# A change to a kernel

A Trainium2 kernel in raw Bass. Each change is traced through the code before it is run; then its result is given, and at the end why.

## The inputs

From the reference program:

~~~python
kernel_name = 'mk_conv_preact_d4_conv_nhwc768_r4_536b5c'
~~~

The reference program's inputs, by name, type and shape:

~~~text
x: float32 [1, 16, 16, 192]
L0_conv_qkv_w: float32 [192, 576]
L0_conv_qkv_b: float32 [576]
L0_conv_proj_w: float32 [192, 192]
L0_conv_proj_b: float32 [192]
L0_conv_rel_pos_h: float32 [31, 16]
L0_conv_rel_pos_w: float32 [31, 16]
L1_conv_wq: float32 [192, 192]
L1_conv_bq: float32 [192]
L1_conv_wk: float32 [192, 192]
L1_conv_bk: float32 [192]
L1_conv_wv: float32 [192, 192]
L1_conv_bv: float32 [192]
L1_conv_wo: float32 [192, 192]
L1_conv_bo: float32 [192]
L1_conv_attn_biases: float32 [12, 2]
L1_conv_ln1_g: float32 [192]
L1_conv_ln1_b: float32 [192]
L1_conv_ln3_g: float32 [192]
L1_conv_ln3_b: float32 [192]
L1_conv_w1: float32 [192, 768]
L1_conv_b1: float32 [768]
L1_conv_w2: float32 [768, 192]
L1_conv_b2: float32 [192]
L2_conv_registers: float32 [16, 192]
L2_conv_qkv_w: float32 [576, 192]
L2_conv_qkv_b: float32 [576]
L2_conv_out_w: float32 [192, 192]
L2_conv_out_b: float32 [192]
L3_conv_qkv_w: float32 [576, 192]
L3_conv_qkv_b: float32 [576]
L3_conv_proj_w: float32 [192, 192]
L3_conv_proj_b: float32 [192]
L3_conv_rel_pos_h: float32 [63, 16]
L3_conv_rel_pos_w: float32 [63, 16]
~~~

## The kernel

This version passes the check below. Parts that the changes do not touch are left out, as marked.

~~~python
from contextlib import ExitStack
import numpy as np
import concourse.bass as bass
from concourse import mybir
from concourse.alu_op_type import AluOpType as ALU
ACT = mybir.ActivationFunctionType
AX = mybir.AxisListType
F32 = mybir.dt.float32
F32R = mybir.dt.float32r
BF16 = mybir.dt.bfloat16
SIDE = 16
T = SIDE * SIDE
C = 192
CC = 96
NC = C // CC
HD = 16
NH = C // HD
HPC = CC // HD
P = 128
NG = 3
GH = 4
NPR = 6
DMA_WARM = (2, 3, 3, 2)
TURNS = ((0,), (1,), (2, 3), (4, 5), (6, 7), (8, 9, 10, 11))
COPIES = ((0,), (1,), (2, 3), (4, 5), (6, 7), (8, 9), (10, 11))
TURN_OF = {h: t for t, heads in enumerate(TURNS) for h in heads}
COPY_OF = {h: c for c, heads in enumerate(COPIES) for h in heads}
REG_SLOTS = (2, 6, 10)
REL_PARTS = ((0, 0, slice(0, NG)), (0, 1, slice(0, NG)), (1, 0, slice(0, NG)), (1, 1, slice(0, 1)), (1, 1, slice(1, NG)))
AFTER_MAXIMA = (8, 9)
COPIED_AFTER = {1: 2, 2: 3, 4: 4, 6: 5, 7: 6}
NREG = 16
FF = 768
FM = FF // P
KEY0 = NREG
REG1 = KEY0 + T
KW = REG1 + 32
REACH = (SIDE // 2 + 3) * SIDE
WINDOW = NREG + REACH
GN_GROUP = C // 32
GN_EPS = 1e-5
LN_EPS = 1e-5
NREL = 2 * SIDE - 1
QK_SCALE = HD ** -0.5
MASKED = -2.0 ** 100
LAYERS = 4
REL_LAYERS = (0, 3)
PAIRED = 64 + GH
TURNED = HD // 2 * HPC
KEYS_AT = 64
PACKED = KEYS_AT + TURNED
Q2 = NG * P
BLOCKS = 7
FREE = P - BLOCKS * HD
Q_HIGH, Q_LOW, Q_AGAIN, ROW_HIGH, COL_HIGH, ROW_LOW, COL_LOW = range(BLOCKS)
VEC = {name: 2 * n for n, name in enumerate(
    [f"bk{l}" for l in range(LAYERS)] + ["bkp"]
    + [f"{v}{l}" for l in range(LAYERS) for v in ("bq", "bo")] + ["bqp", "ln1g", "ln1b", "ln3g", "ln3b", "b2"])}
HOT_HALF = NH // 2
ZERO_HEADS = NH // 2
SCALED = ("w0", "w2", "w1", "wp", "w3")
def build(nc, a, out):
    with ExitStack() as ctx:
        def sb(name, shape, dt=F32):
            return ctx.enter_context(nc.sbuf_tensor(name, shape, dt))
        def key_column(l):
            return Q2 if l in REL_LAYERS else C
        def rows_of(stack, block, first=0, last=T):
            return stack[FREE + block:P:BLOCKS, :, first:last]
        def ps(name, shape):
            return ctx.enter_context(nc.psum_tensor(name, shape, F32))
        X = sb("X", [CC, NC, T])
        XN = sb("XN", [CC, NC, T])
        FL = sb("FL", [CC, NC, T])
        MV = sb("MV", [P, 2, 2])
        ST = sb("ST", [P, 2, 6])
        TN = sb("TN", [P, 2, C])
        EPS = sb("EPS", [P, 1])
        VE = sb("VE", [P, 2])
        Y0 = sb("Y0", [P, 2])
        YN = sb("YN", [P, 2])
        QF = sb("QF", [CC, NC, T])
        KF = sb("KF", [CC, NC, T])
        QH = sb("QH", [CC, NC, T], F32R)
        QL = sb("QL", [CC, NC, T], F32R)
        KH = sb("KH", [CC, NC, T], F32R)
        KL = sb("KL", [CC, NC, T], F32R)
        QHL = sb("QHL", [P, NG, T], F32R)
        RF = {part: sb(f"RF{part}", [TURNED, NC, T]) for part in "qk"}
        ROWH = sb("ROWH", [PAIRED, NG, T], F32R)
        ROWL = sb("ROWL", [PAIRED, NG, T], F32R)
        COLH = sb("COLH", [64, NG, T], F32R)
        COLL = sb("COLL", [64, NG, T], F32R)
        QS = [sb(f"QS{i}", [P, NH, T], F32R) for i in range(2)]
        KS = sb("KS", [P, NH, KW], F32R)
        VX = sb("VX", [P, 2, NH, 32])
        VR = sb("VR", [P, NH, 32])
        PR = sb("PR", [P, NPR, 2 * T])
        PG = [sb(f"PG{i}", [P, T]) for i in range(2)]
        NM = sb("NM", [P, len(TURNS), 2, 32], F32R)
        TURNED_U = sb("TURNED_U", [P, T // 32, 32])
        TURNED_O = sb("TURNED_O", [P, T // 32, 32])
        RD = sb("RD", [P, T // 32, 1])
        O = [sb(f"O{i}", [P, T]) for i in range(NG)]
        SUMS = sb("SUMS", [CC, NC, 2])
        SQUARED = sb("SQUARED", [CC, NC, T])
        GM = sb("GM", [CC, NC, 2])
        GT = sb("GT", [CC, 6, NC])
        WQKV = [sb(f"WQKV{l}", [CC, NC, key_column(l) + 2 * C]) for l in range(LAYERS)]
        WP = sb("WP", [CC, NC, NC * PACKED])
        WO = [sb(f"WO{l}", [P, NG, C]) for l in range(LAYERS)]
        VB = sb("VB", [P, LAYERS, C])
# ... lines 113 to 115 left out
        VECS = sb("VECS", [PACKED, 2 * len(VEC)])
        QBIAS = sb("QBIAS", [P, len(REL_LAYERS), NG])
        RELT = sb("RELT", [P, 4, GH * 32])
        RELH = sb("RELH", [P, 4, GH * 32], F32R)
        RELL = sb("RELL", [P, 4, GH * 32], F32R)
        ROPE = sb("ROPE", [PACKED, 2, T])
        GAVG = sb("GAVG", [CC, CC])
        HOT = sb("HOT", [P, T])
        PCOL = sb("PCOL", [P, 3])
        ABT = sb("ABT", [P, 2, NH])
        ABH = sb("ABH", [P, 2, NH], F32R)
        ABL = sb("ABL", [P, 2, NH])
        ABS = sb("ABS", [P, 3, NH])
        REGT = sb("REGT", [CC, NC, P])
        KRF = sb("KRF", [CC, NC, NREG])
        KRH = sb("KRH", [CC, NC, NREG], F32R)
        KRL = sb("KRL", [CC, NC, NREG], F32R)
        VRB = sb("VRB", [P, C])
        WARM = sb("WARM", [P, 512], BF16)
        IDF = sb("IDF", [P, P])
        IDR = sb("IDR", [P, P], F32R)
        RINGS = [[ps(f"RING{r}{i}", [P, 512]) for i in range(2)] for r in range(2)]
        PA = ps("PA", [P, 512])
        PB = ps("PB", [P, 512])
        PC = [ps(f"PC{i}", [P, 512]) for i in range(2)]
        def y_psum(i):
            return (PA, PB)[i][0:CC, 0:T]
        def stats_psum(i):
            return (PA, PB)[i][0:CC, 0:2]
        def tokens_psum(q):
            return PC[q][:, 0:C]
        def hidden(m):
            return PR[:, m // 2, m % 2 * T:(m % 2 + 1) * T]
        RING_OF = {"q": 1, "w": 1, "vr": 1, "r": 1, "e": 1, "f": 1}
        MAXIMA = [PB, RINGS[0][1], RINGS[0][0]]
        def ring_order(l):
            found = [("q", l, 0), ("w", l, 0)] if l in REL_LAYERS else []
            found += [("vr", 1, 0)] if l == 1 else []
            for h in range(NH):
                if l == 2 and h in REG_SLOTS:
                    found.append(("r", l, h // GH))
                if h not in AFTER_MAXIMA:
                    found.append(("e", l, h))
            if l == 1:
                found += [("f", l, m) for m in range(FM // 2)]
            return found
        def readers(kind, l, i):
            return {"e": [("probs", i + 1)], "r": [("reg probs", i + 1)],
                    "f": [("hid", 2 * i + 2)], "q": [("ql", NG)], "w": [("rel l", len(REL_PARTS))], "vr": [("vr", 1)]}[kind]
        uses = [[], []]
        for l in range(LAYERS):
            for use in ring_order(l):
                uses[RING_OF[use[0]]].append(use)
        number = {use: n for ring in uses for n, use in enumerate(ring)}
        def rel_bank(l, w, b):
            if w == 0:
                return PC[b]
            return slot("w", l, 0) if b else PA
        def rel_psum(l, w, b):
            if w == 0:
                return rel_bank(l, w, b)[0:PAIRED, 0:NG * P].rearrange("p (g r x) -> p g r x", g=NG, r=2)
            return rel_bank(l, w, b)[0:64, 0:NG * P].rearrange("p (c g r) -> p g r c", c=SIDE // 2, g=NG)
        def q_psum(l, g):
            return (PA, PC[1], slot("q", l, 0))[g][:, 0:T]
        def chunk_psum(part, l, i):
            return (PC[part == "k"] if i else PA if part == "q" else PB)[0:CC, 0:T]
        def swapped_rows(part):
            return slice(KEYS_AT, PACKED) if part == "k" else slice(0, TURNED)
        def swapped_psum(i):
            return (PC[0] if i else PA)[0:PACKED, T:2 * T]
        def by_parity(tile):
            return tile.rearrange("p (m r c) -> p r m c", m=SIDE // 2, r=2)
        def in_order(tile):
            return tile.rearrange("p (r m c) -> p m r c", r=2, m=SIDE // 2)
        def rel_part(tiles, w, b):
            if w == 0:
                return tiles[0][:, :, :].rearrange("p g (r b x) -> p b g r x", r=2, b=2)[:, b]
            return tiles[1][:, :, :].rearrange("p g (r b c) -> p b g r c", r=SIDE, b=2)[:, b]
        def reach(l, k):
            if l != 2:
                return slice(0, T)
            return slice(T - REACH, T) if k else slice(0, REACH)
        def half(tile, l, k):
            n = REACH if l == 2 else T
            return tile[:, k * n:(k + 1) * n]
        def turn_bank(t):
            return PC[1] if t in (1, 3) else PA
        def exponents(l, h):
            return RINGS[0][h % 2] if h in AFTER_MAXIMA else slot("e", l, h)
        def slot(*use):
            return RINGS[RING_OF[use[0]]][number[use] % 2]
        loads = [("x", X, "xT"), ("w0", WQKV[0], "w0"), ("hot", HOT, "hot"),
# ... lines 208 to 214 left out
        names += ["ident", "eps", "backgrounds", "warm", "keys zero", "act chain", "dve chain", "pool chain", "hot rows",
                  "one rows", "zero rows", "kr psum", "kr f", "kr parts", "kr stack", "vr psum", "vr", "ab cols",
                  "ab rows", "mask rows", "k scaled", "rel hi", "rel lo", "idr", "rows clear", "stored", "hid psum", "hid", "ff psum"]
        signals = {name: {l: count for l in range(LAYERS)} for name, count in {
            "squares": NC, "gstats": NC, "ve": NC, "gm": NC, "nv": NC, "y0": NC, "xn": 2,
            "v psum": 1, "max psum": NH, "max": NH, "v": 2, "mt psum": len(TURNS), "mt": len(COPIES),
            "scores": NH, "probs": NH, "pv": NH, "o": NG, "y psum": NC}.items()}
        signals |= {name: {l: NC for l in range(LAYERS)} for name in ("kh", "kl")}
        signals |= {"q psum": {0: NG, 1: NC, 2: NC, 3: NG}, "k psum": {l: NC for l in range(LAYERS)},
                    "turned": {1: 4 * NC}, "qf": {1: NC}, "kf": {1: NC},
                    "qh": {0: NG, 1: NC, 2: NC, 3: NG}, "ql": {0: NG, 1: NC, 2: NC, 3: NG},
                    "q stack": {0: 5 * 16, 1: 3 * 16, 2: 2 * 16, 3: 5 * 16},
                    "k stack": {l: (3 if l in REL_LAYERS else 2) * 16 for l in range(LAYERS)},
                    "later heads": {l: (1 if l in REL_LAYERS else 4) * 16 for l in range(LAYERS)}}
        signals |= {"later keys": {l: 2 * 16 for l in range(LAYERS)},
                    "first rows": {0: 4 * 16, 1: 16, 2: 2 * 16, 3: 4 * 16}}
        signals |= {"x": {l: 3 * NC if l == 1 else NC for l in range(LAYERS)}, "sums": {0: 1}}
        signals |= {name: {l: count for l in REL_LAYERS} for name, count in {
            "rel psum": 4, "rel h": len(REL_PARTS), "rel l": len(REL_PARTS), "second heads": 4 * 16, "third heads": 4 * 16,
# ... lines 234 to 239 left out
        sems = {name: ctx.enter_context(nc.semaphore(name.replace(" ", "_"))) for name in names}
        def sem(name):
            return sems[name]
        def upto(name, l, count):
            return sems[name], sum(c for k, c in signals[name].items() if k < l) + count
        def loaded(eng, *what):
            for name in what:
                eng.wait_ge(sem(f"{name} loaded"), 16)
        def vec(name, i, rows=slice(0, CC)):
            return VECS[rows, VEC[name] + i:VEC[name] + i + 1]
        block = ctx.enter_context(nc.Block())
        @block.sync
        def _(sync):
            def load(wanted):
                for name, tile, src in wanted:
                    dst = tile[:, :, :] if len(tile.shape) == 3 else tile[:, :]
                    sync.dma_start(dst, a[src]).then_inc(sem(f"{name} loaded"), 16)
            load(loads)
            for l in range(LAYERS):
                def move(signal, stack, src, done, count=None):
                    sync.wait_ge(*upto(signal, l, count or signals[signal][l]))
                    sync.dma_start(stack.bitcast(F32), src.bitcast(F32)).then_inc(sem(done), 16)
# ... lines 262 to 273 left out
                def move_group(signal, block, src, g, count):
                    move(signal, rows_of(queries, block)[:, g * GH:(g + 1) * GH], src[:, g, :],
                         ("q stack", "second heads", "third heads")[g], count)
                def high_queries(g):
                    for block in (Q_AGAIN, Q_HIGH):
                        move_group("qh", block, QHL[0:64], g, g + 1)
                def low_queries(g):
                    move_group("ql", Q_LOW, QHL[64:128], g, g + 1)
# ... lines 282 to 288 left out
                def row_terms(g):
                    for name, block, src in (("rel h", ROW_HIGH, ROWH), ("rel l", ROW_LOW, ROWL))[:2 if g else 1]:
                        for r in range(2):
                            places = slice(r * P, (r + 1) * P)
                            first = 0 if r else GH
                            move(name, rows_of(queries, block)[:, g * GH:(g + 1) * GH, places], src[first:first + 64, g, places],
                                 ("q stack", "second heads", "third heads")[g], 2)
# ... lines 296 to 306 left out
        def _(pool):
# ... lines 308 to 320 left out
            def background(n, tile, value):
                g.memset(tile, value).then_inc(sem("backgrounds"), 1)
                pool.wait_ge(sem("backgrounds"), n)
# ... lines 324 to 331 left out
            def scale_keys(name, w, first=C):
                loaded(pool, name)
                g.tensor_scalar(w[:, :, first:first + C], w[:, :, first:first + C], QK_SCALE, None, ALU.mult)\
                    .then_inc(sem("k scaled"), 1)
                pool.wait_ge(sem("k scaled"), 2 + SCALED.index(name))
# ... lines 337 to 339 left out
            def move_first_rows(l):
                if l == 2:
                    pool.wait_ge(*upto("ql", l, 1))
                    pool.dma_start(rows_of(QS[l % 2], Q_LOW)[:, 0:HPC].bitcast(F32), QL[:, 0, :].bitcast(F32))\
                        .then_inc(sem("first rows"), 16)
                pool.wait_ge(*upto("kh", l, 1))
                pool.dma_start(rows_of(KS, Q_LOW, KEY0, REG1)[:, 0:HPC].bitcast(F32), KH[:, 0, :].bitcast(F32))\
                    .then_inc(sem("first rows"), 16)
            def move_column_terms(l, g, done):
                heads = slice(g * GH, (g + 1) * GH)
                for name, block, src in (("rel h", COL_HIGH, COLH), ("rel l", COL_LOW, COLL)):
                    pool.wait_ge(*upto(name, l, 5 if g else 4))
                    pool.dma_start(rows_of(QS[l % 2], block)[:, heads].bitcast(F32), src[:, g, :].bitcast(F32))\
                        .then_inc(sem(done), 16)
            for l in range(LAYERS):
# ... lines 355 to 357 left out
                if l in REL_LAYERS:
                    for group, done in ((1, "second queries"), (2, "third queries")):
                        heads = slice(group * GH, (group + 1) * GH)
                        pool.wait_ge(*upto("qh", l, group + 1))
                        for block in (Q_AGAIN, Q_HIGH):
                            pool.dma_start(rows_of(QS[l % 2], block)[:, heads].bitcast(F32), QHL[0:64, group, :].bitcast(F32))\
                                .then_inc(sem(done), 16)
                        pool.wait_ge(*upto("ql", l, group + 1))
                        pool.dma_start(rows_of(QS[l % 2], Q_LOW)[:, heads].bitcast(F32), QHL[64:128, group, :].bitcast(F32))\
                            .then_inc(sem(done), 16)
                    pool.wait_ge(*upto("rel l", l, 2))
                    for r in range(2):
                        places = slice(r * P, (r + 1) * P)
# ... lines 371 to 377 left out
                if l == 0:
                    background(4, VR[:, :, :], 0.0)
                    loaded(pool, "abt", "pcol", "hot")
                    g.tensor_scalar(ABH[:, :, :], ABT[:, :, :], 1.0, None, ALU.mult).then_inc(sem("ab cols"), 1)
                    pool.wait_ge(sem("ab cols"), 1)
                    g.tensor_tensor(ABL[:, :, :], ABT[:, :, :], ABH[:, :, :].bitcast(F32), ALU.subtract).then_inc(sem("ab cols"), 1)
                    g.tensor_scalar(ABS[:, 0:2, :], ABH[:, :, :].bitcast(F32), PCOL[:, 0:1], None, ALU.mult).then_inc(sem("ab cols"), 1)
                    pool.wait_ge(sem("ab cols"), 3)
                    g.tensor_scalar(ABL[:, :, :], ABL[:, :, :], PCOL[:, 1:2], None, ALU.mult).then_inc(sem("ab cols"), 1)
                    pool.wait_ge(sem("ab cols"), 4)
                    g.tensor_tensor(ABS[:, 0:2, :], ABS[:, 0:2, :], ABL[:, :, :], ALU.add).then_inc(sem("ab cols"), 1)
                    pool.wait_ge(sem("ab cols"), 5)
                    g.tensor_tensor(ABS[:, 2, :], ABS[:, 0, :], ABS[:, 1, :], ALU.subtract).then_inc(sem("ab cols"), 1)
                    pool.wait_ge(sem("ab cols"), 6)
                    for h in range(NH):
                        g.tensor_scalar(QS[1][:, h, :], HOT[:, :], ABS[:, 2, h:h + 1], ABS[:, 1, h:h + 1], ALU.mult, ALU.add).then_inc(sem("ab rows"), 1)
                        pool.wait_ge(sem("ab rows"), h + 1)
                    scale_keys("w2", WQKV[2])
# ... lines 396 to 400 left out
                        if m < NC - 1:
                            ins.then_inc(sem("pool chain"), 1)
                            pool.wait_ge(sem("pool chain"), 2)
                    ins.then_inc(sem("k scaled"), 1)
                    pool.wait_ge(sem("k scaled"), 2 + SCALED.index("wp"))
                    scale_keys("w3", WQKV[3], Q2)
                if l == 1:
                    pool.wait_ge(sem("ab rows"), NH)
                    move_first_rows(1)
                    pool.wait_ge(sem("turned"), 6)
                    g.tensor_tensor(QF[0:TURNED, 1, :], QF[0:TURNED, 1, :], RF["q"][:, 1, :], ALU.add).then_inc(sem("qf"), 1)
                    pool.wait_ge(*upto("qh", 1, 2))
                    g.tensor_tensor(QL[:, 1, :], QF[:, 1, :], QH[:, 1, :].bitcast(F32), ALU.subtract).then_inc(sem("ql"), 1)
                    pool.wait_ge(*upto("scores", 0, NH))
                    pool.wait_ge(sem("kr parts"), 2)
                    for col in (0, REG1):
                        for block, src in ((Q_HIGH, KRH), (Q_LOW, KRH), (Q_AGAIN, KRL)):
                            for i in range(NC):
                                pool.dma_start(rows_of(KS, block, col, col + NREG)[:, i * HPC:(i + 1) * HPC], src[:, i, :])\
# ... lines 420 to 424 left out
        def _(act):
            n = [0]
            def link(ins):
                n[0] += 1
                ins.then_inc(sem("act chain"), 1)
                act.wait_ge(sem("act chain"), n[0])
            A = nc.scalar.activation
            def rel_parts():
                loaded(act, "relt")
                A(RELH[:, :, :], RELT[:, :, :], ACT.Copy).then_inc(sem("rel hi"), 1)
            def hot_rows():
                loaded(act, "hot")
                A(KS[:, 0:HOT_HALF, KEY0:REG1], HOT[:, None, :].to_broadcast([P, HOT_HALF, T]), ACT.Copy)\
                    .then_inc(sem("hot rows"), 1)
            def register_keys():
                act.wait_ge(sem("kr psum"), 1)
                for i in range(NC):
                    A(KRF[:, i, :], RINGS[0][1][0:CC, i * NREG:(i + 1) * NREG], ACT.Identity,
                      bias=vec("bk2", i)).then_inc(sem("kr f"), 1)
            def squares(l):
                if l == 0:
                    loaded(act, "x")
                for i in range(NC):
                    if l:
                        act.wait_ge(*upto("x", l - 1, signals["x"][l - 1] - NC + i + 1))
                    A(SQUARED[:, i, :], X[:, i, :], ACT.Square, accum_out=SUMS[:, i, 1:2]).then_inc(sem("squares"), 1)
            def rsqrt_gn(l):
                if l == 0:
                    act.wait_ge(sem("eps"), 1)
                for i in range(NC):
                    act.wait_ge(*upto("ve", l, i + 1))
                    link(A(GT[:, 1, i:i + 1], GT[:, 0, i:i + 1], ACT.Ln, scale=-1.0, bias=EPS[0:CC, :]))
                    A(GT[:, 2, i:i + 1], GT[:, 1, i:i + 1], ACT.Exp, scale=-0.5).then_inc(sem("y0"), 1)
            def layer_norm(t):
                act.wait_ge(*upto("ln stats", t, 2))
                A(Y0[:, :], MV[:, :, 1], ACT.Ln, bias=EPS[:, :]).then_inc(sem("ln ln"), 1)
                act.wait_ge(*upto("ln ln", t, 1))
                A(Y0[:, :], Y0[:, :], ACT.Exp, scale=-0.5).then_inc(sem("ln y0"), 1)
                g, b = ("ln1g", "ln1b") if t == 1 else ("ln3g", "ln3b")
                act.wait_ge(*upto("ln back", t, 1))
                A(XN[:, 0, :], y_psum(0), ACT.Identity, bias=vec(b, 0), scale=vec(g, 0)).then_inc(sem("ni"), 1)
            def k_high(l, i):
                act.wait_ge(*upto("k psum", l, i + 1))
                A(KH[:, i, :], chunk_psum("k", l, i), ACT.Identity, bias=vec(f"bk{l}", i)).then_inc(sem("kh"), 1)
            def move_keys(l, i):
                act.wait_ge(*upto("kh", l, i + 1))
                heads = slice(i * HPC, (i + 1) * HPC)
                for block in (Q_HIGH, Q_LOW) if i else (Q_HIGH,):
                    act.dma_start(rows_of(KS, block, KEY0, REG1)[:, heads].bitcast(F32), KH[:, i, :].bitcast(F32))\
                        .then_inc(sem("later keys" if i else "k stack"), 16)
            def queries_keys(l):
                if l == 1:
                    for i in range(NC):
                        act.wait_ge(*upto("qf", 1, i + 1))
                        A(QH[:, i, :], QF[:, i, :], ACT.Copy).then_inc(sem("qh"), 1)
                        act.wait_ge(*upto("kf", 1, i + 1))
                        A(KH[:, i, :], KF[:, i, :], ACT.Copy).then_inc(sem("kh"), 1)
                        move_keys(l, i)
# ... lines 483 to 505 left out
            def maxima(l, c):
                heads = COPIES[c]
                t = TURN_OF[heads[0]]
                act.wait_ge(*upto("mt psum", l, t + 1))
                A(QS[l % 2][0:GH, heads[0]:heads[-1] + 1, :], turn_bank(t)[0:GH, None, 0:T].to_broadcast([GH, len(heads), T]),
                  ACT.Copy).then_inc(sem("mt"), 1)
            def probs(l, h):
                act.wait_ge(*upto("scores", l, h + 1))
                if h >= NPR:
                    act.wait_ge(*upto("pv", l, h - NPR + 1))
                n = 2 * (REACH if l == 2 else T)
                A(PR[:, h % NPR, 0:n], exponents(l, h)[:, 0:n], ACT.Exp).then_inc(sem("probs"), 1)
            def reg_probs(l, g):
                act.wait_ge(*upto("reg psum", l, g + 1))
                if g >= 2:
                    act.wait_ge(*upto("pv", l, GH * (g - 1)))
                A(PG[g % 2][:, :], slot("r", l, g)[:, 0:T], ACT.Exp).then_inc(sem("reg probs"), 1)
# ... lines 523 to 525 left out
            for l in range(LAYERS):
# ... lines 527 to 543 left out
                if l == 1:
# ... lines 545 to 547 left out
                    for m in range(FM):
                        act.wait_ge(sem("hid psum"), m // 2 + 1)
                        A(hidden(m), slot("f", 1, m // 2)[:, m % 2 * T:(m % 2 + 1) * T], ACT.Gelu, bias=B1[:, m:m + 1])\
                            .then_inc(sem("hid"), 1)
                    act.preload_act_table_set("natural_log_exp_and_others")
            act.wait_ge(*upto("x", 3, NC))
            act.dma_start(out[:, 1, :], X[:, 1, :]).then_inc(sem("stored"), 16)
        @block.vector
        def _(dve):
            n = [0]
            def link(ins):
                n[0] += 1
                ins.then_inc(sem("dve chain"), 1)
                dve.wait_ge(sem("dve chain"), n[0])
            V = nc.vector
            def selectors():
                dve.wait_ge(sem("ident"), 1)
                V.tensor_copy(IDR[:, :], IDF[:, :]).then_inc(sem("idr"), 1)
            def rel_parts():
                dve.wait_ge(sem("rel hi"), 1)
                V.tensor_tensor(RELL[:, :, :], RELT[:, :, :], RELH[:, :, :].bitcast(F32), ALU.subtract)\
                    .then_inc(sem("rel lo"), 1)
            def group_norm(l, dst):
                if l == 0:
                    V.tensor_reduce(SUMS[:, :, 0], X[:, :, :], AX.X, ALU.add).then_inc(sem("sums"), 1)
                def row(n, i):
                    return GT[:, n, i:i + 1]
                def variance(i):
                    dve.wait_ge(*upto("gstats", l, i + 1))
                    mean, square = stats_psum(i)[:, 0:1], stats_psum(i)[:, 1:2]
                    V.tensor_scalar(row(0, i), mean, mean, square, ALU.mult, ALU.subtract).then_inc(sem("ve"), 1)
                    V.tensor_copy(GM[:, i, :], stats_psum(i)).then_inc(sem("gm"), 1)
                def half_variance(i):
                    dve.wait_ge(*upto("ve", l, i + 1))
                    V.tensor_scalar(row(3, i), row(0, i), -GN_EPS, 0.5, ALU.add, ALU.mult).then_inc(sem("nv"), 1)
                def inverse_root(i):
                    dve.wait_ge(*upto("y0", l, i + 1))
                    dve.wait_ge(*upto("nv", l, i + 1))
                    link(V.tensor_scalar(row(4, i), row(2, i), row(2, i), row(3, i), ALU.mult, ALU.mult))
                    link(V.scalar_tensor_tensor(out=row(5, i), in0=row(4, i), scalar=1.5, in1=row(2, i),
                                                op0=ALU.add, op1=ALU.mult))
                def applied(i):
                    dve.wait_ge(*upto("gm", l, i + 1))
                    V.tensor_scalar(dst[:, i, :], X[:, i, :], GM[:, i, 0:1], row(5, i),
                                    ALU.subtract, ALU.mult).then_inc(sem("xn"), 1)
                variance(0)
                half_variance(0)
# ... lines 595 to 600 left out
            def layer_norm(t):
# ... lines 602 to 607 left out
                dve.wait_ge(*upto("ln stats", t, 2))
                V.tensor_scalar(VE[:, :], MV[:, :, 1], LN_EPS, None, ALU.add).then_inc(sem("ln ve"), 1)
                dve.wait_ge(*upto("ln ve", t, 1))
                dve.wait_ge(*upto("ln y0", t, 1))
# ... lines 612 to 614 left out
                V.scalar_tensor_tensor(out=YN[:, :], in0=YN[:, :], scalar=1.5, in1=Y0[:, :],
                                       op0=ALU.add, op1=ALU.mult).then_inc(sem("ln yn"), 1)
                dve.wait_ge(*upto("ln yn", t, 1))
                for q in range(2):
                    V.tensor_scalar(TN[:, q, :], tokens_psum(q), MV[:, q, 0:1], YN[:, q:q + 1], ALU.subtract, ALU.mult)\
                        .then_inc(sem("ln normed"), 1)
                g, b = ("ln1g", "ln1b") if t == 1 else ("ln3g", "ln3b")
                dve.wait_ge(*upto("ln back", t, 2))
                V.tensor_scalar(XN[:, 1, :], y_psum(1), vec(g, 1), vec(b, 1), ALU.mult, ALU.add).then_inc(sem("nj"), 1)
            def hi_lo(src, hi, lo, src_ready, hi_signal, hi_ready, lo_signal):
                dve.wait_ge(*src_ready)
                V.tensor_copy(hi, src).then_inc(sem(hi_signal), 1)
                dve.wait_ge(*hi_ready)
                V.tensor_tensor(lo, src, hi.bitcast(F32), ALU.subtract).then_inc(sem(lo_signal), 1)
            def rotated(part, i, dst, done):
                dve.wait_ge(*upto(f"{part} psum", 1, i + 1))
                V.scalar_tensor_tensor(out=dst[:, i, :], in0=chunk_psum(part, 1, i), scalar=vec(f"b{part}1", i),
                                       in1=ROPE[0:CC, 0, :], op0=ALU.add, op1=ALU.mult).then_inc(sem("turned"), 1)
                rows = swapped_rows(part)
                V.scalar_tensor_tensor(out=RF[part][:, i, :], in0=swapped_psum(i)[rows], scalar=vec(f"b{part}p", i, rows),
                                       in1=ROPE[rows, 1, :], op0=ALU.add, op1=ALU.mult).then_inc(sem("turned"), 1)
                if part == "k" or i == 0:
                    dve.wait_ge(sem("turned"), 4 * i + (4 if part == "k" else 2))
                    V.tensor_tensor(dst[0:TURNED, i, :], dst[0:TURNED, i, :], RF[part][:, i, :], ALU.add).then_inc(sem(done), 1)
            def rotated_low(part, i, src, hi, lo):
                dve.wait_ge(*upto(f"{part}h", 1, i + 1))
                V.tensor_tensor(lo[:, i, :], src[:, i, :], hi[:, i, :].bitcast(F32), ALU.subtract)\
                    .then_inc(sem(f"{part}l"), 1)
            def queries_keys(l):
                def low_part(lo, part, hi, bias, ready, done, i):
                    dve.wait_ge(*upto(ready, l, i + 1))
                    V.scalar_tensor_tensor(out=lo[:, i, :], in0=chunk_psum(part, l, i),
                                           scalar=vec(bias, i), in1=hi[:, i, :].bitcast(F32), op0=ALU.add,
                                           op1=ALU.subtract).then_inc(sem(done), 1)
                if l == 1:
                    loaded(dve, "rope")
                    for i in range(NC):
                        rotated("q", i, QF, "qf")
                        rotated("k", i, KF, "kf")
                        if i == 0:
                            dve.wait_ge(*upto("qf", 1, 1))
                            rotated_low("q", 0, QF, QH, QL)
                        else:
                            value_columns(1)
                        rotated_low("k", i, KF, KH, KL)
                else:
                    if l == 2:
# ... lines 662 to 664 left out
                    else:
                        for g in range(NG):
                            dve.wait_ge(*upto("qh", l, g + 1))
                            V.scalar_tensor_tensor(out=QHL[64:128, g, :], in0=q_psum(l, g)[64:128],
                                                   scalar=QBIAS[64:128, REL_LAYERS.index(l), g:g + 1],
                                                   in1=QHL[64:128, g, :].bitcast(F32), op0=ALU.add, op1=ALU.subtract)\
                                .then_inc(sem("ql"), 1)
                        low_part(KL, "k", KH, f"bk{l}", "kh", "kl", 0)
                if l in REL_LAYERS:
                    for n_part, (w, b, groups) in enumerate(REL_PARTS):
                        dve.wait_ge(*upto("rel h", l, n_part + 1))
                        V.tensor_tensor(rel_part((ROWL, COLL), w, b)[:, groups], rel_psum(l, w, b)[:, groups],
                                        rel_part((ROWH, COLH), w, b)[:, groups].bitcast(F32), ALU.subtract).then_inc(sem("rel l"), 1)
                    low_part(KL, "k", KH, f"bk{l}", "kh", "kl", 1)
            def value_columns(l):
                dve.wait_ge(*upto("v psum", l, 1))
                if l == 0:
                    loaded(dve, "vb0")
                    dve.wait_ge(sem("backgrounds"), 1)
                for c in range(2):
                    V.tensor_tensor(VX[:, c, :, 0:HD], RINGS[0][0][:, c * C:(c + 1) * C].rearrange("p (h d) -> p h d", h=NH),
                                    VB[:, l, :].rearrange("p (h d) -> p h d", h=NH), ALU.add).then_inc(sem("v"), 1)
            def maximum(l, h):
                dve.wait_ge(*upto("max psum", l, h + 1))
                n_keys = WINDOW if l == 2 else T
                V.tensor_reduce(NM[:, TURN_OF[h], :, h % GH],
                                MAXIMA[h % 3][:, 0:2 * n_keys].rearrange("p (q k) -> p q k", q=2),
                                AX.X, ALU.max, negate=True).then_inc(sem("max"), 1)
            def normalised(l, g):
                dve.wait_ge(*upto("pv", l, GH * (g + 1)))
                link(V.transpose(TURNED_U[:, :, :].rearrange("p b r -> p (b r)"), PC[g % 2][:, 0:T]))
                link(V.reciprocal(RD[:, :, :], TURNED_U[:, :, HD:HD + 1]))
                link(V.tensor_tensor(TURNED_O[:, :, :], TURNED_U[:, :, :], RD[:, :, :].to_broadcast([P, T // 32, 32]),
                                     ALU.mult))
                V.transpose(O[g][:, :], TURNED_O[:, :, :].rearrange("p b r -> p (b r)")).then_inc(sem("o"), 1)
            def hot_rows():
                loaded(dve, "hot")
                V.tensor_copy(KS[:, HOT_HALF:NH, KEY0:REG1], HOT[:, None, :].to_broadcast([P, NH - HOT_HALF, T]))\
                    .then_inc(sem("hot rows"), 1)
            def registers():
                hi_lo(KRF[:, :, :], KRH[:, :, :], KRL[:, :, :], (sem("kr f"), NC), "kr parts", (sem("kr parts"), 1),
                      "kr parts")
                dve.wait_ge(sem("vr psum"), 1)
                loaded(dve, "vb")
                V.tensor_tensor(VRB[:, :], slot("vr", 1, 0)[:, 0:C], VB[:, 2, :], ALU.add).then_inc(sem("vr"), 1)
            def register_values():
                dve.wait_ge(sem("vr"), 1)
                dve.wait_ge(sem("backgrounds"), 4)
                loaded(dve, "pcol")
                for j in range(GH):
                    q = slice(32 * j, 32 * j + 32)
                    V.tensor_scalar(VR[q, j:NH:GH, 0:HD],
                                    VRB[q, :].rearrange("p (h d) -> p h d", h=NH)[:, j:NH:GH], PCOL[q, 2:3], None,
                                    ALU.mult).then_inc(sem("vr"), 1)
                    V.tensor_copy(VR[q, j:NH:GH, HD:32], PCOL[q, 2:3, None].to_broadcast([32, NG, HD]))\
                        .then_inc(sem("vr"), 1)
            V.memset(QS[0][0:FREE, ZERO_HEADS:NH, :].bitcast(F32), 0.0).then_inc(sem("zero rows"), 1)
            selectors()
# ... lines 723 to 764 left out
        def _(pe):
            M = nc.tensor.matmul
            def keep_warm(bank, n):
                for _ in range(n):
                    M(bank, WARM[:, 0:P], WARM[:, :], start=True, stop=True)
            def take(*use):
                if number[use] >= 2:
                    former = uses[RING_OF[use[0]]][number[use] - 2]
                    for name, count in readers(*former):
                        pe.wait_ge(*upto(name, former[1], count))
                return slot(*use)
            def chunk_ready(ready, k):
                pe.wait_ge(*ready[k])
            def project(dst, w, c0, ready):
                for k in range(NC):
                    chunk_ready(ready, k)
                    ins = M(dst, w[:, k, c0:c0 + CC], XN[:, k, :], start=(k == 0), stop=(k == NC - 1))
                return ins
            def relative(l, w):
                if w == 0:
                    pe.wait_ge(sem("rel lo"), 1)
                    pe.wait_ge(*upto("ql", l, NG))
                else:
                    take("w", l, 0)
                table = 2 * REL_LAYERS.index(l) + w
                if w == 0:
                    for m in range(SIDE // 2):
                        terms = rel_bank(l, w, m // 4)[0:PAIRED, 0:NG * P].rearrange("p (g r m c) -> p m g r c", g=NG, r=2, m=SIDE // 4)
                        queries = QHL[:, :, :].rearrange("p g (r m c) -> p m g r c", r=2, m=SIDE // 2)[:, m]
                        for part in (RELH, RELL):
                            lhsT = part[:, table, (SIDE - 2 - 2 * m) * GH:(NREL - 2 * m) * GH]
                            ins = M(terms[:, m % 4], lhsT, queries, start=(part is RELH), stop=(part is RELL), skip_group_check=True)
                        if m % 4 == 3:
                            ins.then_inc(sem("rel psum"), 1)
                    return
                for i in range(SIDE):
                    terms = rel_bank(l, w, i // 8)[0:64, i % 8 * NG * SIDE:(i % 8 + 1) * NG * SIDE]
                    queries = QHL[:, :, i:T:SIDE]
                    for part in (RELH, RELL):
                        lhsT = part[:, table, (SIDE - 1 - i) * GH:(NREL - i) * GH]
                        ins = M(terms.rearrange("p (g c) -> p g c", g=NG), lhsT, queries, start=(part is RELH),
                                stop=(part is RELL))
                    if i % 8 == 7:
                        ins.then_inc(sem("rel psum"), 1)
            def value_chunk(l, c):
                s = RINGS[0][0][:, c * C:(c + 1) * C]
                for k in range(NC):
                    ins = M(s, XN[:, k, c * P:(c + 1) * P], WQKV[l][:, k, key_column(l) + C:key_column(l) + 2 * C],
                            start=(k == 0), stop=(k == NC - 1))
                if c:
                    ins.then_inc(sem("v psum"), 1)
# ... lines 816 to 837 left out
            def turn_maxima(l, t):
                pe.wait_ge(*upto("max", l, TURNS[t][-1] + 1))
                if t == 0:
                    pe.wait_ge(sem("idr"), 1)
                if t == 1:
                    pe.wait_ge(*upto("kl", l, NC))
                if t >= 2:
                    former = TURNS[t - 1 if t == len(TURNS) - 1 else t - 2]
                    pe.wait_ge(*upto("mt", l, COPY_OF[former[-1]] + 1))
                for q in range(2):
                    ins = M(turn_bank(t)[0:32, q * P:(q + 1) * P], NM[:, t, q, :], IDR[:, :], start=True, stop=True)
                ins.then_inc(sem("mt psum"), 1)
            def reg_scores(l, g):
                s = take("r", l, g)
                pe.wait_ge(*upto("mt", l, COPY_OF[GH * g + GH - 1] + 1))
                for j in range(GH):
                    dst = s[32 * j:32 * j + 32, 0:T]
                    ins = M(dst, KS[:, GH * g + j, REG1:KW].bitcast(F32), QS[l % 2][:, GH * g + j, :].bitcast(F32),
                            start=True, stop=True)
                ins.then_inc(sem("reg psum"), 1)
            def scores(l, h):
                if h in AFTER_MAXIMA:
                    pe.wait_ge(*upto("max", l, NH))
                    s = exponents(l, h)
                else:
                    s = take("e", l, h)
                pe.wait_ge(*upto("mt", l, COPY_OF[h] + 1))
                for k in range(2):
                    ins = M(half(s, l, k), KS[:, h, KEY0 + k * P:KEY0 + (k + 1) * P], QS[l % 2][:, h, reach(l, k)],
                            start=True, stop=True)
                ins.then_inc(sem("scores"), 1)
# ... lines 869 to 875 left out
                        pe.wait_ge(sem("vr"), 1 + 2 * GH)
# ... lines 877 to 880 left out
                def columns(h):
                    return PC[g % 2][32 * (h % GH):32 * (h % GH) + 32, 0:T]
# ... lines 883 to 890 left out
            def out_project(l, g):
                if g == 0:
                    loaded(pe, f"wo{l}")
                pe.wait_ge(*upto("o", l, g + 1))
                for m in range(NC):
                    ins = M(y_psum(m), WO[l][:, g, m * CC:(m + 1) * CC], in_order(O[g][:, :]) if l in REL_LAYERS else O[g][:, :], start=(g == 0),
                            stop=(g == NG - 1), skip_group_check=True)
                    if g == NG - 1:
                        ins.then_inc(sem("y psum"), 1)
            def register_keys():
                s = RINGS[0][1]
                pe.wait_ge(sem("k scaled"), 2 + SCALED.index("w2"))
                for m in range(NC):
                    for k in range(NC):
                        ins = M(s[0:CC, m * NREG:(m + 1) * NREG], WQKV[2][:, k, C + m * CC:C + (m + 1) * CC],
                                REGT[:, k, 0:NREG], start=(k == 0), stop=(k == NC - 1))
                ins.then_inc(sem("kr psum"), 1)
            def register_values():
                loaded(pe, "w2", "regt")
                s = take("vr", 1, 0)
                for k in range(NC):
                    ins = M(s[:, 0:C], REGT[:, k, :], WQKV[2][:, k, 2 * C:3 * C], start=(k == 0), stop=(k == NC - 1))
                ins.then_inc(sem("vr psum"), 1)
            def layer_norm(t, free, ready, n_ready):
                for k in range(NC):
                    pe.wait_ge(ready, n_ready - NC + k + 1)
                    for q in range(2):
                        ins = M(tokens_psum(q)[:, k * CC:(k + 1) * CC], FL[:, k, q * P:(q + 1) * P], IDF[0:CC, 0:CC], start=True, stop=True)
# ... lines 919 to 929 left out
            for l in range(LAYERS):
# ... lines 931 to 955 left out
                if l in REL_LAYERS:
# ... lines 957 to 967 left out
                    pe.wait_ge(sem("k scaled"), 2 + SCALED.index(f"w{l}"))
                    project(chunk_psum("k", l, 0), WQKV[l], Q2, ready).then_inc(sem("k psum"), 1)
                else:
                    if l == 1:
                        loaded(pe, "wp")
                    pe.wait_ge(sem("k scaled"), 2 + SCALED.index("wp" if l == 1 else f"w{l}"))
                    if l == 2:
                        for k in range(NC):
                            chunk_ready(ready, k)
                            for part, c0 in (("q", 0), ("k", C)):
                                ins = M(chunk_psum(part, l, 0), WQKV[l][:, k, c0:c0 + CC], XN[:, k, :], start=(k == 0),
                                        stop=(k == NC - 1), skip_group_check=True)
                                if k == NC - 1:
                                    ins.then_inc(sem(f"{part} psum"), 1)
                    for m in range(1 if l == 2 else 0, NC):
                        for part, c0 in (("q", m * CC), ("k", C + m * CC)):
                            last = project(chunk_psum(part, l, m), WQKV[l], c0, ready)
                            if l == 1 and part == "q":
                                for k in range(NC):
                                    chunk_ready(ready, k)
                                    last = M(swapped_psum(m), WP[:, k, m * PACKED:(m + 1) * PACKED], XN[:, k, :],
                                             start=(k == 0), stop=(k == NC - 1))
                            last.then_inc(sem(f"{part} psum"), 1)
                if l in REL_LAYERS:
                    for w in range(2):
                        relative(l, w)
                        keep_warm(RINGS[0][1][:, :], 2 if w else 1)
                    pe.wait_ge(*upto("rel l", l, 2))
                    project(chunk_psum("k", l, 1), WQKV[l], Q2 + CC, ready).then_inc(sem("k psum"), 1)
                for c in range(2):
                    value_chunk(l, c)
                if l == 0:
# ... lines 1000 to 1084 left out
                        pe.wait_ge(sem("hid"), c + 1)
# ... lines 1086 to 1090 left out
def layouts(inp):
# ... lines 1092 to 1097 left out
    def qk_order(l, w):
        by_head = order_turned if l == 1 else order
        q = w[..., np.tile(order2, (1, 2)).reshape(Q2)] if l in REL_LAYERS else w[..., by_head]
        k = w[..., C + by_head]
        return np.concatenate([q, k, w[..., 2 * C:]], -1)
    def chunks(w):
        return np.ascontiguousarray(w.reshape(NC, CC, -1).transpose(1, 0, 2))
    def column(v):
        return v.reshape(NC, CC).T
    def by_quadrant(w):
        padded = np.zeros((NG, GH, 32, C), f32)
        padded[:, :, :HD] = w.reshape(NG, GH, HD, C)
        return np.ascontiguousarray(padded.transpose(1, 2, 0, 3).reshape(P, NG, C))
    def swapped(w):
        return w.reshape(*w.shape[:-1], NH, 2, HD // 2)[..., ::-1, :].reshape(w.shape)
    def toeplitz(rel):
        t = np.zeros((2, HD, GH, 32, GH), f32)
        for j in range(GH):
            t[:, :, j, :NREL, j] = rel[:NREL][::-1].T
        return t.reshape(P, GH * 32)
    L = {k: np.asarray(v) for k, v in inp.items()}
# ... lines 1119 to 1126 left out
    def packed(q, k):
        both = np.zeros((*q.shape[:-1], NC, PACKED), f32)
        for w, first in ((q, 0), (k, KEYS_AT)):
            turned = swapped(w)[..., order_turned].reshape(*w.shape[:-1], NC, CC)[..., :TURNED]
            both[..., first:first + TURNED] = turned
        return both
# ... lines 1133 to 1137 left out
    for name, rows in (("bqp", slice(0, TURNED)), ("bkp", slice(KEYS_AT, PACKED))):
# ... lines 1139 to 1186 left out
def kernel(**inputs):
    import concourse.bacc as bacc
    from concourse.bass_utils import run_bass_kernel_spmd
    nc = bacc.Bacc("TRN2", target_bir_lowering=False, num_devices=1)
    arrays = layouts(inputs)
    args = {name: nc.dram_tensor(f"in_{name}", v.shape, F32, kind="ExternalInput").ap() for name, v in arrays.items()}
    out = nc.dram_tensor("out_xT", (CC, NC, T), F32, kind="ExternalOutput").ap()
    build(nc, args, out)
    r = run_bass_kernel_spmd(nc, [{f"in_{name}": v for name, v in arrays.items()}], core_ids=[0])
    got = r.results[0]["out_xT"]
    return got.transpose(2, 1, 0).reshape(1, SIDE, SIDE, C)
~~~

## The check

Each version is built for the chip and then run in the instruction-level simulator with its race detector on. The run must end, and the outputs must be finite and agree with the reference within bounds. A version can fail by a data race, a semaphore race, a deadlock, NaN or inf, wrong values, a read of memory that it has not written, or a refusal by the build. The simulator fills memory that was never written with NaN and refuses most reads of bytes that still belong to an earlier tile.

## Change 1, to the kernel above

~~~diff
--- before.py
+++ after.py
@@ -146,11 +146,11 @@
             return PC[q][:, 0:C]
         def hidden(m):
             return PR[:, m // 2, m % 2 * T:(m % 2 + 1) * T]
-        RING_OF = {"q": 1, "w": 1, "vr": 1, "r": 1, "e": 1, "f": 1}
+        RING_OF = {"q": 1, "w": 1, "vr": 1, "s": 1, "r": 1, "e": 1, "f": 1}
         MAXIMA = [PB, RINGS[0][1], RINGS[0][0]]
         def ring_order(l):
             found = [("q", l, 0), ("w", l, 0)] if l in REL_LAYERS else []
-            found += [("vr", 1, 0)] if l == 1 else []
+            found += [("vr", 1, 0), ("s", 1, 0), ("s", 1, 1)] if l == 1 else []
             for h in range(NH):
                 if l == 2 and h in REG_SLOTS:
                     found.append(("r", l, h // GH))
@@ -161,7 +161,8 @@
             return found
         def readers(kind, l, i):
             return {"e": [("probs", i + 1)], "r": [("reg probs", i + 1)],
-                    "f": [("hid", 2 * i + 2)], "q": [("ql", NG)], "w": [("rel l", len(REL_PARTS))], "vr": [("vr", 1)]}[kind]
+                    "f": [("hid", 2 * i + 2)], "q": [("ql", NG)], "w": [("rel l", len(REL_PARTS))], "vr": [("vr", 1)],
+                    "s": [("turned", 4 * i + 2)]}[kind]
         uses = [[], []]
         for l in range(LAYERS):
             for use in ring_order(l):
@@ -182,7 +183,7 @@
         def swapped_rows(part):
             return slice(KEYS_AT, PACKED) if part == "k" else slice(0, TURNED)
         def swapped_psum(i):
-            return (PC[0] if i else PA)[0:PACKED, T:2 * T]
+            return slot("s", 1, i)[0:PACKED, 0:T]
         def by_parity(tile):
             return tile.rearrange("p (m r c) -> p r m c", m=SIDE // 2, r=2)
         def in_order(tile):
@@ -221,7 +222,7 @@
             "scores": NH, "probs": NH, "pv": NH, "o": NG, "y psum": NC}.items()}
         signals |= {name: {l: NC for l in range(LAYERS)} for name in ("kh", "kl")}
         signals |= {"q psum": {0: NG, 1: NC, 2: NC, 3: NG}, "k psum": {l: NC for l in range(LAYERS)},
-                    "turned": {1: 4 * NC}, "qf": {1: NC}, "kf": {1: NC},
+                    "turned": {1: 4 * NC}, "swapped psum": {1: NC}, "qf": {1: NC}, "kf": {1: NC},
                     "qh": {0: NG, 1: NC, 2: NC, 3: NG}, "ql": {0: NG, 1: NC, 2: NC, 3: NG},
                     "q stack": {0: 5 * 16, 1: 3 * 16, 2: 2 * 16, 3: 5 * 16},
                     "k stack": {l: (3 if l in REL_LAYERS else 2) * 16 for l in range(LAYERS)},
@@ -407,7 +408,7 @@
                 if l == 1:
                     pool.wait_ge(sem("ab rows"), NH)
                     move_first_rows(1)
-                    pool.wait_ge(sem("turned"), 6)
+                    pool.wait_ge(sem("turned"), 7)
                     g.tensor_tensor(QF[0:TURNED, 1, :], QF[0:TURNED, 1, :], RF["q"][:, 1, :], ALU.add).then_inc(sem("qf"), 1)
                     pool.wait_ge(*upto("qh", 1, 2))
                     g.tensor_tensor(QL[:, 1, :], QF[:, 1, :], QH[:, 1, :].bitcast(F32), ALU.subtract).then_inc(sem("ql"), 1)
@@ -626,15 +627,18 @@
                 V.tensor_copy(hi, src).then_inc(sem(hi_signal), 1)
                 dve.wait_ge(*hi_ready)
                 V.tensor_tensor(lo, src, hi.bitcast(F32), ALU.subtract).then_inc(sem(lo_signal), 1)
+            def swapped_turned(i):
+                dve.wait_ge(*upto("swapped psum", 1, i + 1))
+                for part in "qk":
+                    rows = swapped_rows(part)
+                    V.scalar_tensor_tensor(out=RF[part][:, i, :], in0=swapped_psum(i)[rows], scalar=vec(f"b{part}p", i, rows),
+                                           in1=ROPE[rows, 1, :], op0=ALU.add, op1=ALU.mult).then_inc(sem("turned"), 1)
             def rotated(part, i, dst, done):
                 dve.wait_ge(*upto(f"{part} psum", 1, i + 1))
                 V.scalar_tensor_tensor(out=dst[:, i, :], in0=chunk_psum(part, 1, i), scalar=vec(f"b{part}1", i),
                                        in1=ROPE[0:CC, 0, :], op0=ALU.add, op1=ALU.mult).then_inc(sem("turned"), 1)
-                rows = swapped_rows(part)
-                V.scalar_tensor_tensor(out=RF[part][:, i, :], in0=swapped_psum(i)[rows], scalar=vec(f"b{part}p", i, rows),
-                                       in1=ROPE[rows, 1, :], op0=ALU.add, op1=ALU.mult).then_inc(sem("turned"), 1)
                 if part == "k" or i == 0:
-                    dve.wait_ge(sem("turned"), 4 * i + (4 if part == "k" else 2))
+                    dve.wait_ge(sem("turned"), 4 * i + (4 if part == "k" else 3))
                     V.tensor_tensor(dst[0:TURNED, i, :], dst[0:TURNED, i, :], RF[part][:, i, :], ALU.add).then_inc(sem(done), 1)
             def rotated_low(part, i, src, hi, lo):
                 dve.wait_ge(*upto(f"{part}h", 1, i + 1))
@@ -649,6 +653,7 @@
                 if l == 1:
                     loaded(dve, "rope")
                     for i in range(NC):
+                        swapped_turned(i)
                         rotated("q", i, QF, "qf")
                         rotated("k", i, KF, "kf")
                         if i == 0:
@@ -980,14 +985,15 @@
                                 if k == NC - 1:
                                     ins.then_inc(sem(f"{part} psum"), 1)
                     for m in range(1 if l == 2 else 0, NC):
+                        if l == 1:
+                            take("s", 1, m)
+                            for k in range(NC):
+                                chunk_ready(ready, k)
+                                ins = M(swapped_psum(m), WP[:, k, m * PACKED:(m + 1) * PACKED], XN[:, k, :],
+                                        start=(k == 0), stop=(k == NC - 1))
+                            ins.then_inc(sem("swapped psum"), 1)
                         for part, c0 in (("q", m * CC), ("k", C + m * CC)):
-                            last = project(chunk_psum(part, l, m), WQKV[l], c0, ready)
-                            if l == 1 and part == "q":
-                                for k in range(NC):
-                                    chunk_ready(ready, k)
-                                    last = M(swapped_psum(m), WP[:, k, m * PACKED:(m + 1) * PACKED], XN[:, k, :],
-                                             start=(k == 0), stop=(k == NC - 1))
-                            last.then_inc(sem(f"{part} psum"), 1)
+                            project(chunk_psum(part, l, m), WQKV[l], c0, ready).then_inc(sem(f"{part} psum"), 1)
                 if l in REL_LAYERS:
                     for w in range(2):
                         relative(l, w)
~~~

### Trace

1. Hunks in order.
 - `RING_OF` gains `"s": 1`. `ring_order(1)` gains `("s",1,0)` and `("s",1,1)` after `("vr",1,0)`.
 - `readers` gains `"s": [("turned", 4 * i + 2)]`.
 - `swapped_psum(i)` moves from columns T:2T of PA or PC[0] to `slot("s", 1, i)[0:PACKED, 0:T]`.
 - `signals` gains `"swapped psum": {1: NC}`.
 - The Pool wait on `turned` goes from 6 to 7.
 - DVE: new `swapped_turned(i)`. `rotated` loses its swapped half, and its q wait goes from 2 to 3.
 - DVE `queries_keys(1)` calls `swapped_turned(i)` first.
 - PE: the swapped product precedes q and k, behind `take("s", 1, m)`, with its own increment.

2. Ring numbers. Layer 0 lists q, w and ten e uses (heads 0-7, 10, 11): q=0, w=1, e0..e7=2..9, e10=10, e11=11. Layer 1 before: vr=12, e0=13, e1=14. Now: vr=12, s0=13, s1=14, e0=15, e1=16, ..., e7=22, e10=23, e11=24, f=25, 26, 27. Everything after the insertion shifts by two, so every later use keeps its bank and only layer 1's first formers change. `number` is filled before any `slot("s", ...)` is evaluated. s0 lies in RINGS[1][1] and s1 in RINGS[1][0].

3. Does `take` protect the new writes? s0 has former 11, e(0,11): it waits for `probs` of layer 0 at 12, the ACT read of RINGS[1][1]. s1 has former 12, vr: it waits for `vr` at 1, the DVE read in `registers()`. e(1,0), number 15, has former s0 and waits for `turned` 2. e(1,1), number 16, has former s1 and waits for `turned` 6. e(1,2) has former e(1,0), `probs` 1. The old wait of e(1,0) on probs(0,12) is now held by s0, earlier on the same queue; the old wait of e(1,1) on vr is held by s1. Nothing is lost.

4. Do the `turned` values mean what the waits assume? DVE order for i=0: RF q = 1, RF k = 2, QF product = 3, KF product = 4. For i=1: 5, 6, 7, 8. Reader of s0: 2, both reads of that bank. Reader of s1: 4+2 = 6, both reads. `rotated("q",0)` adds RF q to QF at a wait of 3, covering 1 and 3. `rotated("k",0)` waits 4, covering RF k and KF. `rotated("k",1)` waits 8. The Pool's add of QF chunk 1 needs 5 (RF q) and 7 (QF); its wait is 7. The old value of 6 would have missed QF here, and the hunk changed it. Only DVE increments `turned`, and the Trainium skill's PSUM page gives the VectorE queue as strict FIFO, so the counts close.

5. Can PE and DVE wait on each other? PE m=0: s0, q0, k0. DVE i=0: waits `swapped psum` 1, then `q psum` 1, then `k psum` 1. PE issues exactly in that order. PE m=1: `take("s",1,1)` waits for `vr` 1, then s1, q1 and k1; DVE i=1 waits `swapped psum` 2. The wait on `vr` is new at this place: formerly it stood at e(1,1). It is satisfied only if PE's `register_values()` and DVE's `registers()` come before s1 and `swapped_turned(1)` on their queues. If `registers()` came after `queries_keys(1)`, the two engines would hang. The call sites are left out on both engines (lines 723-764 and 931-955 or 1000-1084), so this stays unproven. `take("vr")` needs only layer 0's probs(0,10), and the ring order lists vr ahead of layer 1's work, which agrees with a call in the gap before the projections. No printed line places it later.

6. Does `registers()` itself depend on something later? It needs `kr f` 2 from ACT `register_keys`, which needs `kr psum`, which needs `k scaled` for w2. Pool scales w2 in its l == 0 branch, before the l == 1 branch that waits on `turned`. No printed wait closes a cycle. The Pool wait on `kr parts` 2 stands after its `turned` wait and blocks nothing on DVE.

7. PE, DVE and ACT on one bank. Layer 1 projections write PA and PB (chunk 0), PC[0] and PC[1] (chunk 1), and RINGS[1][1] and RINGS[1][0]. While DVE reads s0, PE writes q0 in PA, k0 in PB, then s1 in the other ring bank after `vr`. Then PC[0] and PC[1]. No overlap. `value_chunk` uses RINGS[0][0]. The printed `keep_warm` uses RINGS[0][1]; other calls are left out. The banks of PA and PC[0] now carry only q, so a second group beside q is gone.

8. Accumulation flags. Each s product has start at k=0 and stop at k=1 into [112, 256] fp32, 1 KiB of one bank. Its start clears the bank's bits, but the former contents have already been read, as step 3 shows. q0 no longer shares its bank with another start.

9. Operands. `swapped_psum(i)[rows]` starts at partition 0 or 64, as `ROPE[rows]` and `vec(..., rows)` do; there is one PSUM tensor and one SBUF tensor input, so no pair of SBUF tensor inputs in different quadrants. RF has 48 rows, matching rows 64:112. ROPE is loaded before the loop by `loaded(dve, "rope")`. WP was awaited before the m loop by `loaded(pe, "wp")` and the `k scaled` wait; XN by `chunk_ready`.

10. What relied on `q psum` covering the swapped product? DVE's swapped read, which now waits on `swapped psum`. The other `q psum` readers need only q. Later `k psum` increments follow the swapped product in PE order, so they still cover it.

11. Does the semaphore exist? `turned`, `qf` and `kf` appear only in `signals` among printed lines, yet `sem("turned")` works, so the keys of `signals` reach `names` in a left-out line. `swapped psum` follows that way. One more semaphore is little against the 256 on the core, of which some are reserved.

12. Weighing. Bank reuse, counts, the Pool's changed threshold and PE-DVE order all close. The riskiest access is s1 writing RINGS[1][0] over vr, closed by `take("s", 1, m)` waiting on `vr`. The residual doubt is a hang if the unseen `registers()` call comes after layer 1's projections. The forecast is a pass.

Verdict before the run: it passes the check (chance of passing: 80 in 100).

### Result

The version passed the check. It also gave the right result on a Trainium2 chip.

## Why change 1 passed

A near version failed with a data race:

~~~text
PsumBankConflict: PSUM bank conflict (core 0): DVE READ(PA) and the earlier PE WRITE(PA) both use PSUM bank 4, partitions 0-31, and nothing orders them: the earlier instruction is PE instruction #209 and engine DVE is only synchronized with PE instructions through #207.
Prior Instruction I-1504 :  PE Matmult wait:S[nj]>=1 out=[dt.float32@PA_set:[[512, 96], [1, 256]]] in=[dt.float32@XN_set+256:[[512, 96], [1, 256]], dt.float32@WQKV1_set+576:[[1152, 96], [1, 96]]] start_tensor_calc=False stop_tensor_calc=True tile_size=(128, 128) tile_position=(0, 0)  update:S[q_psum]++1
[cut]
~~~

From that version to this one:

~~~diff
--- before.py
+++ after.py
@@ -147,9 +147,9 @@
         def hidden(m):
             return PR[:, m // 2, m % 2 * T:(m % 2 + 1) * T]
-        RING_OF = {"q": 1, "w": 1, "vr": 1, "r": 1, "e": 1, "f": 1}
+        RING_OF = {"q": 1, "w": 1, "vr": 1, "s": 1, "r": 1, "e": 1, "f": 1}
         MAXIMA = [PB, RINGS[0][1], RINGS[0][0]]
         def ring_order(l):
             found = [("q", l, 0), ("w", l, 0)] if l in REL_LAYERS else []
-            found += [("vr", 1, 0)] if l == 1 else []
+            found += [("vr", 1, 0), ("s", 1, 0), ("s", 1, 1)] if l == 1 else []
             for h in range(NH):
                 if l == 2 and h in REG_SLOTS:
@@ -162,5 +162,6 @@
         def readers(kind, l, i):
             return {"e": [("probs", i + 1)], "r": [("reg probs", i + 1)],
-                    "f": [("hid", 2 * i + 2)], "q": [("ql", NG)], "w": [("rel l", len(REL_PARTS))], "vr": [("vr", 1)]}[kind]
+                    "f": [("hid", 2 * i + 2)], "q": [("ql", NG)], "w": [("rel l", len(REL_PARTS))], "vr": [("vr", 1)],
+                    "s": [("turned", 4 * i + 2)]}[kind]
         uses = [[], []]
         for l in range(LAYERS):
@@ -183,5 +184,5 @@
             return slice(KEYS_AT, PACKED) if part == "k" else slice(0, TURNED)
         def swapped_psum(i):
-            return (PC[0] if i else PA)[0:PACKED, T:2 * T]
+            return slot("s", 1, i)[0:PACKED, 0:T]
         def by_parity(tile):
             return tile.rearrange("p (m r c) -> p r m c", m=SIDE // 2, r=2)
@@ -986,4 +987,5 @@
                     for m in range(1 if l == 2 else 0, NC):
                         if l == 1:
+                            take("s", 1, m)
                             for k in range(NC):
                                 chunk_ready(ready, k)
~~~

The riskiest place is the early swapped product. PE issues it first, increments `swapped psum`, and goes straight on to `project(chunk_psum(part, l, m), ...)` for q, which writes PA (m=0) or PC[0] (m=1). DVE's `swapped_turned(i)` waits only for `swapped psum`, so its read can overlap those q matmuls.

The near version kept `swapped_psum(i)` at `(PC[0] if i else PA)[0:PACKED, T:2 * T]`. The message shows DVE synchronized through PE #207 while PE #209, the q matmul with update `q_psum`, writes PA. Different columns do not help. The PSUM skill page says two engines must be kept apart by bank and quadrant, not by address, and the checker enforced that.

Here `return slot("s", 1, i)[0:PACKED, 0:T]` puts the product in RINGS[1][1] and RINGS[1][0], which no q or k projection of layer 1 writes. `take("s", 1, m)` holds the write until the former user is read: `probs` 12 of layer 0 for s0, `vr` 1 for s1. The reader entry `4 * i + 2` then makes e(1,0) wait for `turned` 2 and e(1,1) for 6, when both DVE reads of each bank are done.

In the original kernel the swapped matmuls came after q and the read waited for the shared `q psum`, so both were complete.

The trace in hindsight. The forecast was right. Step 7 decided it: while DVE reads s0, PE writes q0 in PA, another bank, which is the pair the near version got wrong. Steps 2 to 4 carry the rest; their ring numbers, formers and `turned` values recount correctly. Step 12 ranks s1 over vr as the riskiest access, whereas the near run shows a PE q write against DVE's swapped read; step 7 had already closed that pair. Steps 5 and 11 rested on left-out lines. The completed runs settle both doubts: `registers()` is placed so that no hang arises, and the `swapped psum` semaphore exists.

To carry over. When a matmul result gets its own earlier signal, check which bank the next matmuls on PE write before the reader finishes. If it is the same bank and quadrant, disjoint columns do not separate them; if the result moves to a shared ring, check the former user's reader count and the new one.
